# A change to a kernel

A Trainium2 kernel in raw Bass. Each change is traced through the code before it is run; then its result is given, and at the end why.

## The inputs

From the reference program:

~~~python
kernel_name = 'mk_hybrid_d2_jaxref_r8_84f127'
~~~

The reference program's inputs, by name, type and shape:

~~~text
L0_attn_a_x: float32 [2, 1024, 128]
L0_attn_a_x_r: float32 [128]
L0_attn_a_x_w: float32 [128]
L0_attn_a_x_k: float32 [128]
L0_attn_a_x_v: float32 [128]
L0_attn_a_x_a: float32 [128]
L0_attn_a_x_b: float32 [128]
L0_attn_a_x_g: float32 [128]
L0_attn_a_W_r: float32 [128, 128]
L0_attn_a_W_w: float32 [128, 128]
L0_attn_a_W_k: float32 [128, 128]
L0_attn_a_W_v: float32 [128, 128]
L0_attn_a_W_a: float32 [128, 128]
L0_attn_a_W_b: float32 [128, 128]
L0_attn_a_W_g: float32 [128, 128]
L0_attn_a_W_o: float32 [128, 128]
L0_attn_a_b_o: float32 [128]
L0_attn_a_gn_w: float32 [128]
L0_attn_a_gn_b: float32 [128]
L0_attn_b_gamma1: float32 [128]
L0_attn_b_beta1: float32 [128]
L0_attn_b_wq: float32 [128, 16, 8]
L0_attn_b_wk: float32 [128, 16, 8]
L0_attn_b_wv: float32 [128, 16, 8]
L0_attn_b_wo: float32 [16, 8, 128]
L0_attn_b_w1: float32 [128, 512]
L0_attn_b_b1: float32 [512]
L0_attn_b_w2: float32 [512, 128]
L0_attn_b_b2: float32 [128]
L0_ffn_W_router: float32 [128, 4]
L0_ffn_W1: float32 [4, 128, 512]
L0_ffn_b1: float32 [4, 512]
L0_ffn_Wo: float32 [512, 128]
L0_ffn_bo: float32 [128]
L0_ffn_ln_gamma: float32 [128]
L0_ffn_ln_beta: float32 [128]
L1_attn_a_Wq: bfloat16 [1024, 128]
L1_attn_a_bq: bfloat16 [1024]
L1_attn_a_Wk: bfloat16 [1024, 128]
L1_attn_a_bk: bfloat16 [1024]
L1_attn_a_Wv: bfloat16 [1024, 128]
L1_attn_a_bv: bfloat16 [1024]
L1_attn_a_Wo: bfloat16 [128, 1024]
L1_attn_a_bo: bfloat16 [128]
L1_attn_b_in_proj_w: float32 [128, 544]
L1_attn_b_conv_k: float32 [4, 1, 544]
L1_attn_b_conv_b: float32 [544]
L1_attn_b_theta: float32 [1, 1, 32, 8, 1]
L1_attn_b_decay_slopes: float32 [28]
L1_attn_b_anchor_slopes: float32 [4]
L1_attn_b_score_scale: float32 [32]
L1_attn_b_deriv_logits: float32 [3]
L1_attn_b_W_re: float32 [8, 8]
L1_attn_b_W_im: float32 [8, 8]
L1_attn_b_norm_scale: float32 [16]
L1_attn_b_out_proj_w: float32 [256, 128]
L1_ffn_Wq: float32 [128, 2560]
L1_ffn_Wkv: float32 [128, 5120]
L1_ffn_Ws: float32 [128, 40]
L1_ffn_Wd: float32 [128, 40]
L1_ffn_Wo: float32 [64, 640]
~~~

## The kernel

This version passes the check below. Parts that the changes do not touch are left out, as marked.

~~~python
from contextlib import ExitStack, contextmanager
import concourse.bass as bass
import numpy as np
from concourse import mybir
F32 = mybir.dt.float32
BF16 = mybir.dt.bfloat16
ALU = mybir.AluOpType
ACT = mybir.ActivationFunctionType
AX = mybir.AxisListType
P = 128
BATCH = 2
SEQ = 1024
# ... lines 13 to 30 left out
        before = self.n
# ... lines 32 to 41 left out
        sb = lambda name, shape, dt=F32: ctx.enter_context(nc.sbuf_tensor(name, shape, dt))
# ... lines 43 to 106 left out
def load_stage(core):
    nc = core.nc
    with ExitStack() as ctx:
# ... lines 110 to 112 left out
        def _(sp):
            sp.dma_start(core.x[:], core.dram["x"].rearrange("b (t p) c -> p (b t) c", p=P)).then_inc(loaded, 16)
            sp.dma_start(core.ident[:], core.dram["identity"]).then_inc(loaded, 16)
            sp.wait_ge(loaded, 32)
def store_stage(core):
    nc = core.nc
    with nc.semaphore("result_out") as stored, nc.Block() as block:
        @block.sync
        def _(sp):
            sp.dma_start(core.dram["out"].rearrange("b (t p) c -> p (b t) c", p=P), core.x[:]).then_inc(stored, 16)
            sp.wait_ge(stored, 16)
def rwkv_stage(core):
# ... lines 125 to 137 left out
    with ExitStack() as ctx:
        sb = lambda name, shape, dt=F32: ctx.enter_context(nc.sbuf_tensor(tag + name, shape, dt))
# ... lines 140 to 208 left out
        def _(sp):
            for dst, src in ((weights[:], d["rw_w"].rearrange("k c n -> c k n")), (mix[:], d["rw_mix"]), (pool2[:], d["rw_pool2"]),
                             (spread2[:], d["rw_spread2"])):
                sp.dma_start(dst, src).then_inc(first_in, 16)
            for dst, src in ((give[:], d["rw_give"]), (same[:], d["rw_same"]), (eye[:], d["rw_eye"]), (pick[:], d["rw_pick"]),
                             (head[:], d["head_mask"]), (gn[:], d["rw_gn"]), (bo[:], d["rw_bo"].partition_broadcast(P))):
                sp.dma_start(dst, src).then_inc(rest_in, 16)
# ... lines 216 to 645 left out
def routed_ffn_stage(core, tag):
    nc, d = core.nc, core.dram
    E, I = 4, 512
# ... lines 649 to 652 left out
    with ExitStack() as ctx:
        sb = lambda name, shape, dt=F32: ctx.enter_context(nc.sbuf_tensor(tag + name, shape, dt))
# ... lines 655 to 684 left out
        def _(sp):
            sp.dma_start(w_router[:], d["W_router"]).then_inc(router_in, 16)
            sp.dma_start(w1[:], d["W1"].rearrange("e c i -> c e i")).then_inc(w1_in, 16)
            sp.wait_ge(b1_clear, 1)
            for part in range(PARTS):
                sp.dma_start(b1[part * GAP:part * GAP + E], d["b1"]).then_inc(b1_in, 16)
            for dst, src in ((wo[:], d["Wo"].rearrange("(j p) c -> p j c", p=P)), (bo[:], d["bo"].partition_broadcast(P)),
                             (gamma[:], d["gamma"].partition_broadcast(P)), (beta[:], d["beta"].partition_broadcast(P))):
                sp.dma_start(dst, src).then_inc(rows_in, 16)
# ... lines 694 to 892 left out
def linear_attention_stage(core):
# ... lines 894 to 900 left out
    with ExitStack() as ctx:
        sb = lambda name, shape, dt=F32: ctx.enter_context(nc.sbuf_tensor(tag + name, shape, dt))
# ... lines 903 to 941 left out
        def _(sp):
            with nc.allow_non_contiguous_dma("a scale and a bias per partition"):
                sp.dma_start(gamma[:], d["la_gamma"].unsqueeze(1)).then_inc(gamma_in, 16)
                sp.dma_start(beta[:], d["la_beta"].unsqueeze(1)).then_inc(gamma_in, 16)
            for dst, src in ((wq[:], d["la_wq"]), (wkv[:, 0:P], d["la_wk"]), (wkv[:, P:2 * P], d["la_wv"])):
                sp.dma_start(dst, src).then_inc(qkv_in, 16)
            for dst, src in ((head[:], d["head_mask"]), (wo[:], d["la_wo"]), (w1[:], d["la_w1"]),
                             (b1[:], d["la_b1"].rearrange("(j p) -> p j", p=P)),
                             (w2[:], d["la_w2"].rearrange("(j p) c -> p j c", p=P)), (b2[:], d["la_b2"].partition_broadcast(P))):
                with nc.allow_non_contiguous_dma("a bias per partition"):
                    sp.dma_start(dst, src).then_inc(rows_in, 16)
# ... lines 953 to 1259 left out
        sb = lambda name, shape, dt=F32: ctx.enter_context(nc.sbuf_tensor(tag + name, shape, dt))
# ... lines 1261 to 1330 left out
        b, n = j // self.T % 2, 4 * j + 2 * h + 1
        for pool, ready in ((True, self.lo_pool), (False, self.lo_dve)):
            if any(self.on_pool[g % 4] == pool for g in (n - 1, n)):
                pe.wait_ge(ready, self.groups_on(pool, n))
        self.wait_copied(pe, n - 1)
        self.wait_copied(pe, n)
        if h == self.deep - 1 and j:
            pe.wait_ge(self.o_ready, j)
        if h == 0 and j % self.T == 0:
            pe.wait_ge(self.v_split, j // self.T + 1)
        at = (j % 2) * 130 + h * 65
        pt_hi, p_lo = self.pt_hi[:, j % self.deep], self.p_lo[:, j % self.deep]
        for k in range(self.T):
            block = slice(k * P, (k + 1) * P)
            for i, (p, v) in enumerate(((pt_hi, self.v_hi), (pt_hi, self.v_lo), (p_lo, self.v_hi))):
                ins = self.nc.tensor.matmul(self.sums[:, at:at + 65], p[:, h, block], v[:, b, k, h, :],
                                            start=(k == 0 and i == 0), stop=(k == self.T - 1 and i == 2))
        ins.then_inc(self.av_done, 1)
    def act_copy(self, act, j, h, g):
        n = 4 * j + 2 * h + g
        act.wait_ge(self.pt_full, n + 1)
        if j >= self.deep:
            act.wait_ge(self.av_done, 2 * (j - self.deep) + h + 1)
        self.nc.scalar.copy(self.pt[:, j % self.deep, h, g * CHUNK:(g + 1) * CHUNK], self.core.ps[self.home(n)]).then_inc(self.pt_copied, 1)
    def dve_copy(self, dve, j, h, g):
        n = 4 * j + 2 * h + g
        dve.wait_ge(self.pt_full, n + 1)
        if j >= self.deep:
            dve.wait_ge(self.av_done, 2 * (j - self.deep) + h + 1)
        self.nc.vector.tensor_copy(self.pt[:, j % self.deep, h, g * CHUNK:(g + 1) * CHUNK], self.core.ps[self.home(n)]).then_inc(self.pt_copied_dve, 1)
    def act_exp(self, act, j, h):
        act.wait_ge(self.max_ready, 2 * j + h + 1)
        if j >= 2:
            act.wait_ge(self.pt_full, 4 * (j - 2) + 2 * h + 2)
        self.nc.scalar.activation(self.p[:, j % 2, h, :], self.core.banks[:, 2 * h:2 * h + 2, :], ACT.Exp,
                                  bias=self.negmax[:, h:h + 1]).then_inc(self.exp_done, 1)
    def dve_max(self, dve, j, h):
        dve.wait_ge(self.s_full, 2 * j + h + 1)
        self.nc.vector.tensor_reduce(self.negmax[:, h:h + 1], self.core.banks[:, 2 * h:2 * h + 2, :], AX.XY, ALU.max,
                                     negate=True).then_inc(self.max_ready, 1)
    def dve_lo(self, dve, j, h, g):
        n, part = 4 * j + 2 * h + g, slice(g * CHUNK, (g + 1) * CHUNK)
        self.wait_copied(dve, n)
        self.nc.vector.tensor_tensor(self.p_lo[:, j % self.deep, h, part], self.core.ps[self.home(n)], self.pt_hi[:, j % self.deep, h, part],
                                     ALU.subtract).then_inc(self.lo_dve, 1)
    def pool_lo(self, pool, j, h, g):
        n, part = 4 * j + 2 * h + g, slice(g * CHUNK, (g + 1) * CHUNK)
        self.wait_copied(pool, n)
        self.nc.gpsimd.tensor_tensor(self.p_lo[:, j % self.deep, h, part], self.pt[:, j % self.deep, h, part],
                                     self.pt_hi[:, j % self.deep, h, part], ALU.subtract).then_inc(self.lo_pool, 1)
    def dve_normalise(self, dve, j, steps):
        dve.wait_ge(self.av_done, min(2 * j + 1 + self.deep, 2 * steps))
        at = (j % 2) * 130
        o = self.sums[:, at:at + 130].rearrange("p (h c) -> p h c", h=2)
        self.nc.vector.reciprocal(self.recip[:], o[:, :, 64]).then_inc(self.recip_ready, 1)
        dve.wait_ge(self.recip_ready, j + 1)
        self.nc.vector.tensor_tensor(self.o[:, j // self.T % 2, j % self.T], o[:, :, 0:64], self.core.col(self.recip[:], 64),
                                     ALU.mult).then_inc(self.o_ready, 1)
    def act_split_values(self, act, unit, ready):
        act.wait_ge(*ready)
        act.wait_ge(self.ones_ready, 1)
        self.nc.scalar.copy(self.v_hi[:, unit % 2], self.v[:]).then_inc(self.v_split_hi, 1)
    def pool_split_values(self, pool, unit):
        pool.wait_ge(self.v_split_hi, unit + 1)
        self.nc.gpsimd.tensor_tensor(self.v_lo[:, unit % 2], self.v[:], self.v_hi[:, unit % 2], ALU.subtract).then_inc(self.v_split, 1)
def attention_stage(core):
    nc, d = core.nc, core.dram
    PAIRS = 8
    UNITS = PAIRS * BATCH
    tag = "at_"
    with ExitStack() as ctx:
        sb = lambda name, shape, dt=F32: ctx.enter_context(nc.sbuf_tensor(tag + name, shape, dt))
        sem = lambda name: core.semaphore(ctx, tag + name)
        w = sb("w", [P, 3, PAIRS * P], BF16)
        bias_all, bias = sb("bias_all", [P, 2, PAIRS], BF16), sb("bias", [P, 2, PAIRS])
        bv = sb("bv", [P, PAIRS * P], BF16)
        wo_all = sb("wo_all", [P, PAIRS, P], BF16)
        wo = sb("wo", [P, PAIRS, P])
        bo = sb("bo", [P, P], BF16)
        rope = sb("rope", [P, 4, SEQ])
# ... lines 1411 to 1416 stand in the diff
        STEPS = UNITS * hs.T
        q_in, rope_in, rows_in, widened = sem("q_in"), sem("rope_in"), sem("rows_in"), sem("widened")
        var_ready, rstd_ready, normed = sem("var_ready"), sem("rstd_ready"), sem("normed")
        xt_full, hi_ready, mid_ready, rest_ready, lo_ready = (sem(n) for n in ("xt_full", "hi_ready", "mid_ready", "rest_ready", "lo_ready"))
        bias_ready, bo_added = sem("bias_ready"), sem("bo_added")
        proj_full = sem("proj_full")
        straight_ready, crossed_ready, swap_in = sem("straight_ready"), sem("crossed_ready"), [sem(f"swap_in{n}") for n in range(4)]
        q_ready, k_ready = sem("q_ready"), sem("k_ready")
        v_full, v_ready = sem("v_full"), sem("v_ready")
        ot_full, ot_ready = sem("ot_full"), sem("ot_ready")
        y_full, y_added = sem("y_full"), sem("y_added")
        dve_step = sem("dve_step")
        spare = core.ps[7]
        chunk_of = lambda c: slice(c * CHUNK, (c + 1) * CHUNK)
        tiles_of = lambda c: range(4 * c, 4 * c + 4)
        block = core.block(ctx)
# ... lines 1433 to 1438 stand in the diff
                             (bo[:], d["at_bo"].partition_broadcast(P))):
                sp.dma_start(dst, src).then_inc(rows_in, 16)
            for n in range(4 * UNITS):
                sp.wait_ge(crossed_ready, n + 1)
                if n >= 4:
                    sp.wait_ge(q_ready if n % 4 < 2 else k_ready, n // 4 * 2 - 1 + n % 2)
                for i in range(4):
                    sp.dma_start(swapped[32 * i:32 * i + 32, n % 4], crossed[32 * (i ^ 1):32 * (i ^ 1) + 32, n % 4]).then_inc(swap_in[n % 4], 16)
        @block.tensor
        def _(pe):
            def turn_tokens(c):
                pe.wait_ge(normed, c + 1)
                for t in range(4):
                    ins = nc.tensor.transpose(core.ps[4 + c][:, t * P:(t + 1) * P], core.xn[:, 4 * c + t, :], core.ident[:])
                ins.then_inc(xt_full, 1)
            def project(unit, n, out):
                pair, b = unit // BATCH, unit % BATCH
                if n < 4:
                    at = b * SEQ + n % 2 * CHUNK
                    for i in range(3):
                        ins = nc.tensor.matmul(out, w[:, n // 2, pair * P:(pair + 1) * P], xt_parts[:, i, at:at + CHUNK],
                                               start=(i == 0), stop=(i == 2))
                    ins.then_inc(proj_full, 1)
                else:
                    for t in range(4):
                        at = b * SEQ + (4 * (n - 4) + t) * P
                        for i in range(3):
                            ins = nc.tensor.matmul(out[:, t * P:(t + 1) * P], xt_parts[:, i, at:at + P],
                                                   w[:, 2, pair * P:(pair + 1) * P], start=(i == 0), stop=(i == 2))
                    ins.then_inc(v_full, 1)
            def project_beside(unit, n):
                if n == 0:
                    if unit == 1:
                        pe.wait_ge(lo_ready, CHUNKS)
                    else:
                        pe.wait_ge(v_ready, unit * 2)
                    if unit >= 3:
                        pe.wait_ge(y_added, (unit - 2) * 2)
                elif n <= 4:
                    pe.wait_ge(straight_ready, unit * 4 + n)
                else:
                    pe.wait_ge(v_ready, unit * 2 + 1)
                project(unit, n, spare)
            def output(unit, n):
                pair, b = unit // BATCH, unit % BATCH
                if n == 0:
                    pe.wait_ge(v_ready, 2 * min(unit + 3, UNITS))
                    if unit:
                        pe.wait_ge(y_added, unit * 2)
                    pe.wait_ge(hs.o_ready, (unit + 1) * hs.T)
                else:
                    pe.wait_ge(ot_ready, unit * 2 + min(n, 2))
                if n == 3:
                    pe.wait_ge(y_added, unit * 2 + 1)
                for t in range(4):
                    tile = 4 * (n % 2) + t
                    if n < 2:
                        ins = nc.tensor.transpose(spare[:, t * P:(t + 1) * P], hs.o[:, b, tile].rearrange("p h c -> p (h c)"),
                                                  core.ident[:])
                    else:
                        ins = nc.tensor.matmul(spare[:, t * P:(t + 1) * P], o_t[:, tile * P:(tile + 1) * P], wo[:, pair, :],
                                               start=True, stop=True)
                ins.then_inc(ot_full if n < 2 else y_full, 1)
            def beside(unit, t, second):
                if t < 4 and not second or t == 4:
                    if unit + 1 < UNITS:
                        project_beside(unit + 1, t + second)
                elif unit and (t in (5, 6) and not second or t == 7):
                    if unit == 1 and t == 5:
                        pe.wait_ge(widened, 1)
# ... lines 1509 to 1515 stand in the diff
            for n in range(4, 6):
                project(0, n, core.ps[n])
            turn_tokens(2)
            turn_tokens(3)
            pe.wait_ge(q_ready, 2)
            pe.wait_ge(k_ready, 2)
            hs.scores(pe, 0)
            for i in range(2):
                hs.transpose(pe, 0, 0, i, STEPS)
            for j in range(STEPS):
                unit, t = j // hs.T, j % hs.T
                if j + 1 < STEPS:
                    if t == hs.T - 1:
                        pe.wait_ge(q_ready, (unit + 2) * 2)
                        pe.wait_ge(k_ready, (unit + 2) * 2)
                    hs.scores(pe, j + 1)
                for i in range(2):
                    hs.transpose(pe, j, 1, i, STEPS)
                if j:
                    hs.values(pe, j - 1, 1)
                hs.values(pe, j, 0)
                beside(unit, t, 0)
                if j + 1 < STEPS:
                    for i in range(2):
                        hs.transpose(pe, j + 1, 0, i, STEPS)
                beside(unit, t, 1)
            hs.values(pe, STEPS - 1, 1)
            for n in range(4):
                output(UNITS - 1, n)
        @block.scalar
        def _(act):
            def root(c):
                act_tile_rstd(core, act, stat, tiles_of(c), var_ready, rstd_ready, c + 1)
            def high_part(c):
                act.wait_ge(xt_full, c + 1)
                nc.scalar.copy(xt_parts[:, 0, chunk_of(c)], core.ps[4 + c]).then_inc(hi_ready, 1)
            def middle_part(c):
                act.wait_ge(rest_ready, c + 1)
                nc.scalar.copy(xt_parts[:, 1, chunk_of(c)], rest[:, c % 2]).then_inc(mid_ready, 1)
            root(0)
            root(1)
            high_part(0)
            high_part(1)
            root(2)
            middle_part(0)
            middle_part(1)
            root(3)
            for c in range(2, 4):
                high_part(c)
            for c in range(2, 4):
                middle_part(c)
            def copy_outputs(unit, n):
                act.wait_ge(ot_full, unit * 2 + n + 1)
                nc.scalar.copy(o_t[:, n * CHUNK:(n + 1) * CHUNK], spare).then_inc(ot_ready, 1)
            for h in range(2):
                hs.act_exp(act, 0, h)
            hs.act_split_values(act, 0, (v_ready, 2))
            for i in range(2):
                hs.act_copy(act, 0, 0, i)
            for j in range(STEPS):
                unit, t = j // hs.T, j % hs.T
                hs.act_copy(act, j, 1, 0)
                if j + 1 < STEPS:
                    for h in range(2):
                        hs.act_exp(act, j + 1, h)
                    for i in range(2):
                        hs.act_copy(act, j + 1, 0, i)
                if t in (5, 6) and unit:
                    copy_outputs(unit - 1, t - 5)
                if t == 5 and unit + 1 < UNITS:
                    hs.act_split_values(act, unit + 1, (v_ready, (unit + 2) * 2))
            for n in range(2):
                copy_outputs(UNITS - 1, n)
        @block.gpsimd
        def _(pool):
            g = nc.gpsimd
            hs.fill(pool)
            pool.wait_ge(rows_in, 3 * 16)
            g.tensor_copy(wo[:], wo_all[:]).then_inc(widened, 1)
            def sum_halves(unit, n):
                pool.wait_ge(straight_ready, unit * 4 + n + 1)
                pool.wait_ge(swap_in[n], 64 * (unit + 1))
                g.tensor_tensor((hs.q if n < 2 else hs.kt)[:, unit % 2, chunk_of(n % 2)], straight[:, n], swapped[:, n],
                                ALU.add).then_inc(q_ready if n < 2 else k_ready, 1)
            for n in range(4):
                sum_halves(0, n)
            hs.pool_split_values(pool, 0)
            pool.wait_ge(normed, CHUNKS)
            g.tensor_tensor(core.x[:], core.x[:], core.row(bo[:]), ALU.add).then_inc(bo_added, 1)
            for j in range(STEPS):
                unit, t = j // hs.T, j % hs.T
                for i in range(2):
                    hs.pool_lo(pool, j, 0, i)
                hs.pool_lo(pool, j, 1, 0)
                if unit + 1 < UNITS:
                    if t in (2, 3, 4, 5):
                        sum_halves(unit + 1, t - 2)
                    if t == 6:
                        hs.pool_split_values(pool, unit + 1)
                hs.pool_lo(pool, j, 1, 1)
        @block.vector
        def _(dve):
            v = nc.vector
            step = Chain(dve, dve_step)
            def moments_of(c):
                tile_moments(core, step, core.x, moments, stat, tiles_of(c), 1e-5, var_ready)
            def normalise(c):
                dve.wait_ge(rstd_ready, c + 1)
                for t in tiles_of(c):
                    ins = v.tensor_scalar(core.xn[:, t, :], core.x[:, t, :], moments[:, t, 0:1], stat[:, 1, t:t + 1], ALU.subtract, ALU.mult)
                ins.then_inc(normed, 1)
            def rest_of(c):
                dve.wait_ge(hi_ready, c + 1)
                if c >= 2:
                    dve.wait_ge(mid_ready, c - 1)
                v.tensor_tensor(rest[:, c % 2], core.ps[4 + c], xt_parts[:, 0, chunk_of(c)], ALU.subtract).then_inc(rest_ready, 1)
            def low_part(c):
                dve.wait_ge(mid_ready, c + 1)
                v.tensor_tensor(xt_parts[:, 2, chunk_of(c)], rest[:, c % 2], xt_parts[:, 1, chunk_of(c)], ALU.subtract).then_inc(lo_ready, 1)
            def rotate(unit, n, src):
                pair = unit // BATCH
                dve.wait_ge(proj_full, unit * 4 + n + 1)
                if unit:
                    dve.wait_ge(q_ready if n < 2 else k_ready, unit * 2 - 1 + n % 2)
                    dve.wait_ge(swap_in[n], 64 * unit)
                v.scalar_tensor_tensor(out=crossed[:, n], in0=src, scalar=bias[:, n // 2, pair:pair + 1],
                                       in1=rope[:, 2 * (n // 2) + 1, chunk_of(n % 2)], op0=ALU.add, op1=ALU.mult).then_inc(crossed_ready, 1)
                v.scalar_tensor_tensor(out=straight[:, n], in0=src, scalar=bias[:, n // 2, pair:pair + 1],
                                       in1=rope[:, 2 * (n // 2), chunk_of(n % 2)], op0=ALU.add, op1=ALU.mult).then_inc(straight_ready, 1)
            def place_values(unit, n, src):
                pair = unit // BATCH
                if n == 0 and unit:
                    dve.wait_ge(hs.v_split, unit)
                dve.wait_ge(v_full, unit * 2 + n + 1)
                v.tensor_tensor(hs.v[:, 4 * n:4 * n + 4, :, 0:64], src.rearrange("p (t h c) -> p t h c", t=4, h=2),
                                bv[:, pair * P:(pair + 1) * P].rearrange("p (h c) -> p h c", h=2).unsqueeze(1).to_broadcast([P, 4, 2, 64]),
                                ALU.add).then_inc(v_ready, 1)
            def add_outputs(unit, n):
                dve.wait_ge(y_full, unit * 2 + n + 1)
                at = unit % BATCH * hs.T + 4 * n
                if unit >= BATCH:
                    dve.wait_ge(y_added, (unit - 1) * 2)
                else:
                    dve.wait_ge(bo_added, 1)
                v.tensor_tensor(core.x[:, at:at + 4, :], core.x[:, at:at + 4, :], spare.rearrange("p (t c) -> p t c", c=P),
                                ALU.add).then_inc(y_added, 1)
            moments_of(0)
            moments_of(1)
            normalise(0)
            normalise(1)
            dve.wait_ge(q_in, 2 * 16)
            v.tensor_copy(bias[:], bias_all[:]).then_inc(bias_ready, 1)
            moments_of(2)
            rest_of(0)
            rest_of(1)
            low_part(0)
            low_part(1)
            moments_of(3)
            normalise(2)
            normalise(3)
            dve.wait_ge(rope_in, 16)
            dve.wait_ge(bias_ready, 1)
            for n in range(4):
                rotate(0, n, core.ps[n])
            dve.wait_ge(rows_in, 3 * 16)
            for n in range(2):
                place_values(0, n, core.ps[4 + n])
            rest_of(2)
            rest_of(3)
            for h in range(2):
                hs.dve_max(dve, 0, h)
            low_part(2)
            low_part(3)
            for j in range(STEPS):
                unit, t = j // hs.T, j % hs.T
                if j + 1 < STEPS:
                    for h in range(2):
                        hs.dve_max(dve, j + 1, h)
                hs.dve_copy(dve, j, 1, 1)
                if j:
                    hs.dve_normalise(dve, j - 1, STEPS)
                if t < 4 and unit + 1 < UNITS:
                    rotate(unit + 1, t, spare)
                if t == 4 and unit + 1 < UNITS:
                    for n in range(2):
                        place_values(unit + 1, n, spare)
                if t == 7 and unit:
                    for n in range(2):
                        add_outputs(unit - 1, n)
            hs.dve_normalise(dve, STEPS - 1, STEPS)
            for n in range(2):
                add_outputs(UNITS - 1, n)
def expert_attention_stage(core, tag):
    nc, d = core.nc, core.dram
    H, E, D, TOP = 8, 5, 64, 3
    PAIRS = H // 2
    UNITS = PAIRS * BATCH
    ED = E * D
    ROWS_OUT = (P, P, ED - 2 * P)
    T = SEQ // P
    TOTAL = UNITS * T
    LEAD = T + 3
    EARLY = 6 * T + 4 * (LEAD - T)
    DVE_SUMS = (2, 4, 7)
    with ExitStack() as ctx:
        sb = lambda name, shape, dt=F32: ctx.enter_context(nc.sbuf_tensor(tag + name, shape, dt))
        sem = lambda name: core.semaphore(ctx, tag + name)
        w = sb("w", [P, 3 * H, ED])
        w_gate = sb("w_gate", [P, 2 * H * E])
        wo = sb("wo", [P, 3, P])
        moments, stat = sb("moments", [P, TILES, 8]), sb("stat", [P, 2, TILES])
        gate = sb("gate", [P, PAIRS, 2, 2 * TILES, E])
        mask = sb("mask", [P, PAIRS, 2, 2 * TILES, E])
        beats = [sb(f"beats{e}", [P, 6 * 2 * TILES, E - 1 - e]) for e in range(E - 1)]
        lost = sb("lost", [P, 6 * 2 * TILES, E - 1])
        scratch = sb("scratch", [P, 6 * 2 * ED])
        qk_product = scratch[:, 0:4 * 2 * ED].rearrange("p (t k h e c) -> p t k h e c", t=2, k=2, h=2, e=E)
        v_product = scratch[:, 4 * 2 * ED:6 * 2 * ED].rearrange("p (t h e c) -> p t h e c", t=2, h=2, e=E)
        tok = sb("tok", [P, 2, T, 2, D])
        routed = sb("routed", [P, 2, E, D])
        z = sb("z", [P, TILES, ED])
        z_t = sb("z_t", [P, 3, P])
        hs = HeadStream(core, ctx, tag, homes=lambda j: (4, 4, 0, 1) if j < TOTAL - T else (4, 6, 4, 6),
                        on_pool=((0, 0), (1, 1)), sums=5)
        STEPS = UNITS * T
        gate_in, first_in, rest_in = sem("gate_in"), sem("first_in"), sem("rest_in")
        var_ready, rstd_ready, normed = sem("var_ready"), sem("rstd_ready"), sem("normed")
        xt_full, xt_copied = sem("xt_full"), sem("xt_copied")
        gates_full, gates_ready, counts_clear = sem("gates_full"), sem("gates_ready"), sem("counts_clear")
        mask_ready, gates_applied = sem("mask_ready"), sem("gates_applied")
        proj_full = sem("proj_full")
        product_ready = sem("product_ready")
        tok_ready, tok_early, v_early = sem("tok_ready"), sem("tok_early"), sem("v_early")
        v_ready = sem("v_ready")
# ... lines 1750 to 1796 left out
        def _(sp):
            sp.dma_start(w_gate[:], d["ex_gate"]).then_inc(gate_in, 16)
            sp.dma_start(w[:].rearrange("p (k h) n -> p k h n", k=3)[:, :, 0:2],
                         d["ex_w"].rearrange("k c (h n) -> c k h n", n=ED)[:, :, 0:2]).then_inc(first_in, 16)
            for dst, src in ((w[:].rearrange("p (k h) n -> p k h n", k=3)[:, :, 2:H],
# ... lines 1802 to 1804 left out
                sp.dma_start(dst, src).then_inc(rest_in, 16)
# ... lines 1806 to 2167 left out
def ssm_stage(core):
# ... lines 2169 to 2178 left out
    with ExitStack() as ctx:
        sb = lambda name, shape, dt=F32: ctx.enter_context(nc.sbuf_tensor(tag + name, shape, dt))
# ... lines 2181 to 2231 left out
        def _(sp):
            sp.dma_start(w_in[:], d["ss_in"]).then_inc(w_loaded, 16)
            taps_all = d["ss_taps"].partition_broadcast(P)
            with nc.allow_non_contiguous_dma("taps of some channels"):
                sp.dma_start(taps[:, :, 0:P], taps_all[:, :, 0:P]).then_inc(first_taps, 16)
                sp.dma_start(taps[:, :, P:SCORES + K], taps_all[:, :, P:SCORES + K]).then_inc(other_taps, 16)
# ... lines 2238 to 2245 left out
            for dst, src in pairs:
                with nc.allow_non_contiguous_dma("small constants"):
                    sp.dma_start(dst, src).then_inc(loads, 16)
# ... lines 2249 to 2769 left out
~~~

## The check

Each version is built for the chip and then run in the instruction-level simulator with its race detector on. The run must end, and the outputs must be finite and agree with the reference within bounds. A version can fail by a data race, a semaphore race, a deadlock, NaN or inf, wrong values, a read of memory that it has not written, or a refusal by the build. The simulator fills memory that was never written with NaN and refuses most reads of bytes that still belong to an earlier tile.

## Change 1, to the kernel above

~~~diff
--- before.py
+++ after.py
@@ -1411,6 +1411,7 @@
         xt_parts = sb("xt_parts", [P, 3, TOKENS], BF16)
         straight, crossed, swapped = (sb(n, [P, 4, CHUNK]) for n in ("straight", "crossed", "swapped"))
         o_t = sb("o_t", [P, SEQ])
+        scratch_t = sb("scratch_t", [P, 128], BF16)
         moments, stat = sb("moments", [P, TILES, 8]), sb("stat", [P, 2, TILES])
         rest = sb("rest", [P, 2, CHUNK])
         hs = HeadStream(core, ctx, tag, homes=lambda j: (4, 5, 4, 5), on_pool=((0, 0), (0, 1), (1, 0), (1, 1)), on_dve=((1, 1),), deep=2, sums=6)
@@ -1433,6 +1434,8 @@
         @block.sync
         def _(sp):
             sp.dma_start(w[:], d["at_w"].rearrange("k c n -> c k n")).then_inc(q_in, 16)
+            sp.wait_ge(q_in, 16)
+            sp.dma_start(scratch_t[:], w[:, 0, 0:128], transpose=True).then_inc(q_in, 16)
             sp.dma_start(bias_all[:], d["at_bias"]).then_inc(q_in, 16)
             sp.dma_start(rope[:], d["rope"].rearrange("k p s -> p k s")).then_inc(rope_in, 16)
             for dst, src in ((bv[:], d["at_bv"].partition_broadcast(P)), (wo_all[:], d["at_wo"].rearrange("(g p) c -> p g c", p=P)),
@@ -1509,7 +1512,7 @@
                     output(unit - 1, t - 5 + second)
             turn_tokens(0)
             turn_tokens(1)
-            pe.wait_ge(q_in, 2 * 16)
+            pe.wait_ge(q_in, 3 * 16)
             for n in range(4):
                 pe.wait_ge(lo_ready, n % 2 + 1)
                 project(0, n, core.ps[n])
~~~

### Trace

1. The diff, in order:
   - Hunk 1 adds `scratch_t`, an SBUF tensor [128, 128] bf16, 256 bytes per partition.
   - Hunk 2, on the sync queue, adds `sp.wait_ge(q_in, 16)` and a transposing DMA from `w[:, 0, 0:128]` to `scratch_t`, which adds 16 to `q_in`. Both stand between the load of `w` and the load of `bias_all`.
   - Hunk 3 raises the tensor engine's wait on `q_in` from 32 to 48.

2. Space. The growth is 256 bytes per partition. The total cannot be formed from the printed lines, and growth this small does not decide the matter.

3. Is the new operand legal? The Trainium skill's DMA page asks for HWDGE, an SBUF destination, a 2-byte dtype, a partition count that is a multiple of 16, and 32-byte alignment. The queue is `block.sync`; `w` and `scratch_t` are bf16; there are 128 partitions. The source takes partitions from dim 0 and 128 contiguous elements, starting at offset 0 of `w`. Shapes agree, 128 by 128. The exact base address of `scratch_t` is not shown. Nothing printed here calls for a refusal.

4. Who writes the source? `w[:]` is loaded whole by the first DMA, +16. At the new `sp.wait_ge(q_in, 16)`, only that DMA has been issued among the increments of `q_in`, since the transpose and the bias load follow the wait on this same queue. Value 16 therefore means that `w` has landed in full. The source read is ordered. Later accesses of `w` in the printed lines are matmul reads, so they do not conflict with the transpose's read.

5. Does the destination conflict? No printed line reads `scratch_t`, and only the transpose writes it. A second transposing stream does not appear in the printed code of this stage, so the crossbar hazard does not arise here.

6. The tensor engine's count. Increments now are w 16, transpose 16, bias 16, for a total of 48. `pe.wait_ge(q_in, 3 * 16)` needs all three, so it is reachable and unambiguous. The sync queue's own wait needs only its first DMA. No cycle forms.

7. Are there other waits on `q_in`? The vector block has `dve.wait_ge(q_in, 2 * 16)` followed by `v.tensor_copy(bias[:], bias_all[:]).then_inc(bias_ready, 1)`. The diff does not touch it. Before the change the total was 32, so this wait meant that both `w` and `bias_all` had landed. Now the total is 48 and the threshold is still 32.

8. Values by hand. After `w`: 16. The sync engine then issues the transpose and, with no wait between, the load of `bias_all`. Case one: the transpose completes first, giving 32; the vector wait passes while `bias_all` may be unwritten. Case two: bias completes first, giving 32 with the transpose outstanding. Case three: both are partial, for example 8 and 8 engine increments, also 32 with neither complete. The DMA page states that two DMAs in flight on one semaphore can fill each other's count, and that completion is not FIFO per issuing engine. Hence different increments can meet the wait at 32.

9. Does anything else order the vector copy behind the bias load? The vector queue reaches it after `normalise(1)`, whose waits concern `rstd_ready` from the scalar engine. Those depend on `core.x`, not on the bias DMA. The later `dve.wait_ge(rope_in, 16)` comes after the copy, and `bias_ready` comes from the copy itself. The read of `bias_all` is unordered with its DMA write as well, a second fault from the same cause.

10. Rest of the vector path: `rotate(0, n, ...)` reads `bias` after `bias_ready`, so it would take whatever the copy took. If the copy read `bias_all` before its load, it would meet the NaN fill or bytes of an earlier tile, but that depends on timing.

11. Weighing. The ambiguity on `q_in` at 32 exists on every schedule, because transpose and bias are issued back to back without ordering. It is met at the wait, before the copy can race on `bias_all`. The data race is the nearest alternative, and reading unwritten bytes the next. The forecast is a failure as a semaphore race at the vector engine's wait for 32.

Verdict before the run: it fails with a semaphore race (chance of passing: 4 in 100).

### Result

The version failed with a semaphore race.

~~~text
SemaphoreRace: DVE (I-21336) waits for semaphore $255 at_q_in >= 32, which can be met by SP (I-5736) (incremented it to 16), SP (I-5738) (incremented it to 32) and also by SP (I-5736) (incremented it to 16), SP (I-5739) (incremented it to 48): on hardware the wait may pass after either.
~~~

## Trying a fix

Steps 7 and 8 found it: the DVE wait for `at_q_in` >= 32 can be met by SP I-5736 with I-5738, the transpose, or with I-5739, the bias load, which brings 48. The repair must make `dve.wait_ge(q_in, 2 * 16)` count all three DMAs.

~~~diff
--- before.py
+++ after.py
@@ -1667,5 +1667,5 @@
             normalise(0)
             normalise(1)
-            dve.wait_ge(q_in, 2 * 16)
+            dve.wait_ge(q_in, 3 * 16)
             v.tensor_copy(bias[:], bias_all[:]).then_inc(bias_ready, 1)
             moments_of(2)
~~~

The three DMAs add 48 in all, so a wait for 48 needs every one and `bias_all` has landed before the copy. The tensor engine already waits for 48, and the sync wait for 16 precedes the other two DMAs on its queue. None of the DMAs waits for the vector engine, so no cycle forms. The remaining risk is a fault of the transpose that the early stop hid. Chance of passing: 93 in 100.

The patched version passed the check.

The run confirms that 48 is reachable and closes this race; the patched version was not run on a chip. It cures the fault, but the bias copy now also waits for the transpose, whose result it does not use, so that overlap is given up. "The repair must make" is too strong: a semaphore of the transpose's own, waited for before the stage gives up `scratch_t`, with the vector and tensor waits on `q_in` at 32, would also serve by the code (not run).

## Why change 1 failed

A wait for a count is sound if only the increments meant to meet it can do so. The rule comes from the message, and the Trainium skill's DMA page supports it: only a DMA's full count shows that its data has landed, and two DMAs in flight on one semaphore can fill each other's count. In the first passing kernel only `w` and `bias_all` incremented `q_in`, so 32 was the full total and needed both. By that page a chip could be harmed too: `v.tensor_copy(bias[:], bias_all[:])` could read `bias_all` before it has landed. No chip run shows this.

The trace in hindsight. The forecast was right, and steps 7 and 8 hold as the deciding ones; the split in step 8 recounts, 16 + 8 + 8 = 32. Step 9's second fault, the unordered read of `bias_all`, is closed in the patched version by the same wait, since 48 includes the bias load; the message does not report it separately. Step 3 left the base address of `scratch_t` open: the patched version keeps the transpose and passes the check, which closes that doubt for the builder and simulator only. Step 9's remark that the root waits depend on `core.x` leans partly on left-out helpers.

To carry over. When a DMA is added to a semaphore that several engines wait on, recount every wait on it, on all engines. A threshold below the new total is sound only if each DMA that it does not count is ordered after that wait, or after the DMAs that it counts.
